# A change to a kernel

A Trainium2 kernel in raw Bass. Each change is traced through the code before it is run; then its result is given, and at the end why.

## The inputs

From the reference program:

~~~python
kernel_name = 'mk_recurrent_d1_jaxref_r8_9f6400'
~~~

The reference program's inputs, by name, type and shape:

~~~text
L0_attn_x: float32 [8, 256, 256]
L0_attn_w_dq: float32 [192, 256]
L0_attn_w_uq: float32 [256, 192]
L0_attn_w_dkv: float32 [64, 256]
L0_attn_w_uk: float32 [256, 64]
L0_attn_w_uv: float32 [256, 64]
L0_attn_w_qr: float32 [1024, 192]
L0_attn_w_kr: float32 [1024, 256]
L0_attn_w_out: float32 [256, 256]
L0_ffn_Wq: float32 [256, 256]
L0_ffn_Wk: float32 [256, 256]
L0_ffn_Wv: float32 [256, 256]
L0_ffn_Wo: float32 [256, 256]
L0_ffn_w_ln1: float32 [256]
L0_ffn_w_ln2: float32 [256]
L0_ffn_Wr: float32 [8, 256]
L0_ffn_Wg: float32 [8, 512, 256]
L0_ffn_Wu: float32 [8, 512, 256]
L0_ffn_Wd: float32 [8, 256, 512]
~~~

## The kernel

This version passes the check below. Parts that the changes do not touch are left out, as marked.

~~~python
from contextlib import ExitStack
import numpy as np
import concourse.bass as bass
from concourse import mybir
F32 = mybir.dt.float32
F32R = mybir.dt.float32r
BF16 = mybir.dt.bfloat16
U32 = mybir.dt.uint32
ALU = mybir.AluOpType
ACT = mybir.ActivationFunctionType
AX = mybir.AxisListType
P = 128
B, S, E = 8, 256, 256
H, D, RD = 16, 16, 64
CQ, CKV = 192, 64
NE, FF = 8, 512
T = B * S
TT = T // P
ET = E // P
HW = RD + D
MROW = HW
G = 4
NG = H // G
PADV = 32
ST = 64
MROW2 = 3 * D
V1 = D
QC, KC, VC = 0, H * HW, 2 * H * HW
Q2C = VC + H * D
V2C = Q2C + 2 * H * D
WC = V2C + H * D
CH = G * HW
EPS = 1e-5
BIG = -1e30
IT = FF // P
TC = 512
NC = T // TC
WG, WU, WD = 0, ET * FF, 2 * ET * FF
WE = WD + IT * E
def wait(engine, semaphore, value):
    if not isinstance(value, int) or value > 0:
        engine.wait_ge(semaphore, value)
def build(nc, x, w_cols, w_dq, w_uqr, w_dkv, w_ukv, w_out, w_o, w_ln1, w_ln2, w_r, w_experts,
          cosines, sines, ident, mask, mask_t, experts_iota, out):
    ctx = ExitStack()
    with ctx:
        def sb(name, shape, dt=F32, stack=ctx):
            return stack.enter_context(nc.sbuf_tensor(name, shape, dt))
        def sem(name):
            return ctx.enter_context(nc.semaphore(name))
        xn = sb("xn", [P, TT, E])
        s_dram = nc.dram_tensor("mla_branch", (T, E), F32).ap()
        s_view = s_dram.rearrange("(t p) e -> p t e", p=P)
        idf = sb("idf", [P, P])
        ln2 = sb("ln2", [P, ET])
        wr = sb("wr", [P, ET, NE])
        rms1 = sb("rms1", [P, TT])
        mv = sb("mv", [P, TT, 2])
        stats = sb("stats", [P, TT, 6])
# ... lines 60 to 100 stand in the diff
        w_uqr_raw = sb("w_uqr_raw", [P, 2, H * HW], F32, prep)
        w_dq_raw = sb("w_dq_raw", [P, 2, E], F32, prep)
# ... lines 103 to 119 stand in the diff
        ixf = sb("ixf", [P, TT, 2], F32, moe)
        iot = sb("iot", [P, TT, NE], F32, moe)
        gate = sb("gate", [P, 4, TT], F32, moe)
        pick = sb("pick", [P, 2, TT, NE], F32, moe)
        cw = sb("cw", [P, NE, TT], F32, moe)
        sg = sb("sg", [P, 2, TC], F32, moe)
        hf = sb("hf", [P, 2, TC], F32, moe)
# ... lines 127 to 132 left out
        ps = [ctx.enter_context(nc.psum_tensor(f"ps{i}", [P, 512], F32)) for i in range(8)]
# ... lines 134 to 141 left out
        combh = sem("combined_high")
        combl = sem("combined_low")
        wfh = sem("direct_high")
        wdone = sem("direct_low")
# ... lines 146 to 153 stand in the diff
        rbd = sem("rms1_copied")
        tr0 = sem("xT_transposed")
        xthd = sem("xT_high")
        xtld = sem("xT_low")
# ... lines 158 to 171 left out
        pv1 = sem("mla_pv")
# ... lines 173 to 176 left out
        fb1 = sem("mla_heads_back")
        of1 = sem("mla_heads_back_kept")
        o1 = sem("mla_out")
# ... lines 180 to 182 left out
        y2d = sem("mha_qk_scaled")
        v2d = sem("mha_v_kept")
# ... lines 185 to 192 left out
        mte2 = sem("mha_max_kept")
# ... lines 194 to 204 left out
        x2d = sem("ffn_residual")
        st_c = sem("stats2_taken")
        st_d = sem("stats2_joined")
        ms2 = sem("mean_squares2")
        rm2 = sem("rms2_ready")
        xb2d = sem("x2_scaled")
        tr3 = sem("x2_transposed")
        ytd = sem("x2T_scaled")
        x2hd = sem("x2T_high")
        x2ld = sem("x2T_low")
        lgd = sem("router_logits")
        lgk = sem("logits_kept")
        top = sem("top2_found")
# ... lines 218 to 220 left out
        rawd = [sem("expert_loaded_even"), sem("expert_loaded_odd")]
        wehd = sem("expert_high")
        weld = sem("expert_low")
        gd = sem("hg_done")
        ud = sem("hu_done")
        sgd = sem("silu_done")
        hfd = sem("h_done")
        hhd = sem("h_high")
# ... lines 229 to 234 stand in the diff
        fin = sem("result_ready")
        s_out = sem("stored")
# ... lines 237 to 245 stand in the diff
        @block.sync
        def _(sp):
            for dst, src in ((w_dq_raw[0:P, 0, :], w_dq[0:P, :]), (w_dq_raw[0:CQ - P, 1, :], w_dq[P:CQ, :]),
                             (w_uqr_raw[0:P, 0, :], w_uqr[0:P, :]), (w_uqr_raw[0:CQ - P, 1, :], w_uqr[P:CQ, :]),
                             (w_dkv_raw[:, :], w_dkv), (w_ukv_raw[:, :], w_ukv)):
                sp.dma_start(dst, src).then_inc(s_lr, 16)
            for dst, src in ((w_cols_raw[:, :, :], w_cols.rearrange("(m p) n -> p m n", p=P)),
                             (ln1[:, :], w_ln1)):
                sp.dma_start(dst, src).then_inc(s_w, 16)
            for dst, src in ((ln2[:, :], w_ln2),
                             (wr[:, :, :], w_r.rearrange("(m p) n -> p m n", p=P)),
                             (wo1[:, :, :], w_out.rearrange("(m p) e -> p m e", p=P)),
                             (wo2[:, :, :], w_o.rearrange("(m p) e -> p m e", p=P))):
                sp.dma_start(dst, src).then_inc(s_c, 16)
# ... lines 260 to 281 stand in the diff
                for s in range(2):
                    sp.wait_ge(weld, 2 * i + s + 1)
                    sp.dma_start(raw[:, s, :],
                                 w_experts[bass.ds(2 * i + s + 2, 1), :, :].rearrange("o p n -> (o p) n")
                                 ).then_inc(rawd[s], 16)
            o_v = out.rearrange("(t p) e -> p t e", p=P)
            for j in range(TT // 4):
                sp.wait_ge(fin, j + 1)
                sp.dma_start(o_v[:, 4 * j:4 * j + 4, :], xr[:, 4 * j:4 * j + 4, :]).then_inc(s_out, 16)
            sp.wait_ge(s_out, 16 * (TT // 4))
        @block.gpsimd
        def _(pool):
# ... lines 294 to 298 left out
            nc.gpsimd.memset(qs[:, :, :].bitcast(F32), 0.0).then_inc(clear, 1)
            pool.wait_ge(clear, 1)
            nc.gpsimd.memset(v1[:, :, :, V1:V1 + 1], 1.0)
            nc.gpsimd.memset(v2[:, :, :, V1:V1 + 1], 1.0)
            nc.gpsimd.memset(tok[:, 1:4:2, :, MROW:MROW + 1], 1.0)
            nc.gpsimd.memset(ks[:, :, MROW2:MROW2 + 1].bitcast(F32), 1.0)
            nc.gpsimd.memset(qt2[:, :, :].bitcast(F32), 0.0).then_inc(clear, 1)
            pool.wait_ge(st_b, TT + 1)
# ... lines 307 to 321 stand in the diff
                    step_proj(i)
                if i >= 2 and (i - 2) % 9 != 8:
                    step_tr(i - 2, 8 * ((i - 2) // 9) + (i - 2) % 9)
                after.get(i, lambda: None)()
        @block.tensor
        def _(pe):
            def mm(o, a, m, start, stop, **k):
                return nc.tensor.matmul(o, a, m, start=start, stop=stop, skip_group_check=True, **k)
# ... lines 330 to 381 left out
            def close1(b):
                return project_heads(b, ov1, fa1, on1, fb1, of1, wo1, o1)
            def close2(b):
                return project_heads(b, ov2, fa2, on2, fb2, of2, wo2, o2)
# ... lines 386 to 393 left out
            def stage_p1(b, after):
# ... lines 395 to 505 left out
            def stage_t1(b, after):
# ... lines 507 to 510 left out
                heads(b, scores1, st1, ex1, pv1, ov1, v1, before_h0, lambda: wait(pe, x2d, b), max2(b), after)
            def stage_t2(b, max_head, after):
                def before_h0():
                    wait(pe, ex1, 16 * b + 16)
                    wait(pe, md2, 32 * b + 32)
                    wait(pe, v2d, b + 1)
                heads(b, scores2, st2, ex2, pv2, ov2, v2, before_h0, lambda: wait(pe, sd, b + 1), max_head, after)
# ... lines 518 to 522 left out
            pe.wait_ge(wdone, ET)
            def next_mha(b):
                return {2: lambda: project_v2(b), 6: lambda: project_qk2(b, 1)}
            def batch(b, first, more):
# ... lines 527 to 532 left out
                if more:
                    after1[10] = lambda: transpose_x(b + 1)
                stage_t1(b, after1)
                if more:
                    to_tokens, back, project = close1(b)
                    stage_p1(b + 1, {0: lambda: max_t(b, negm2, mx2, mtr2), 1: to_tokens, 4: back, 7: project,
                                     17: lambda: project_qk2(b + 1, 0)})
# ... lines 540 to 550 stand in the diff
                max1(0)(h)
                next_mha(0).get(h, lambda: None)()
            batch(0, True, True)
# ... lines 554 to 576 stand in the diff
                for w0, bank, done, free in ((WG, 0, gd, sgd), (WU, 2, ud, hfd)):
                    wait(pe, free, n - 1)
                    k = 0
                    for wt, xt in ((weh, x2h), (wel, x2h), (weh, x2l)):
                        for m in range(ET):
                            a = wt[:, s, w0 + m * FF + it * P:w0 + m * FF + (it + 1) * P]
                            i = mm(ps[bank + it % 2][:, :], a, xt[:, m, bass.ds(c * TC, TC)], k == 0, k == 5)
                            k += 1
                    i.then_inc(done, 1)
            def down(e, s, c, it):
                n = 16 * e + 4 * c + it
                pe.wait_ge(hld, n + 1)
                if it == 0:
                    wait(pe, yd, 4 * e + c)
                for t in range(TC // P):
                    o = ps[4 + t // 2][:, (t % 2) * E:(t % 2 + 1) * E]
                    for k, (a, m) in enumerate(((hh, weh), (hh, wel), (hl, weh))):
                        i = mm(o, a[:, it % 2, t * P:(t + 1) * P], m[:, s, WD + it * E:WD + (it + 1) * E],
# ... lines 595 to 613 stand in the diff
            with pe.Fori(1, NE // 2 - 1) as i:
                for s in range(2):
                    expert(2 * i + s, s, False, False)
            expert(NE - 2, 0, False, False)
            expert(NE - 1, 1, False, True)
        @block.scalar
        def _(act):
            def copy(o, a):
                return nc.scalar.activation(o, a, ACT.Copy)
            for j in range(2):
                t = slice(TT // 2 * j, TT // 2 * (j + 1))
                act.dma_start(xn[:, t, :], x.rearrange("(t p) e -> p t e", p=P)[:, t, :]).then_inc(s_x[j], 16)
# ... lines 626 to 629 left out
            def products_high(m):
                for c in range(NG + 1):
# ... lines 632 to 634 left out
                    if c < NG:
                        copy(wh[:, m, QC + c * CH:QC + (c + 1) * CH], o[:, 0:CH]).then_inc(combh, 1)
                    else:
                        copy(wh[:, m, KC:VC].rearrange("p (h c) -> p h c", h=H)[:, :, RD:HW],
                             o[:, 0:H * D].rearrange("p (h c) -> p h c", h=H))
                        copy(wh[:, m, VC:VC + H * D], o[:, H * D:2 * H * D]).then_inc(combh, 1)
            products_high(0)
            act.wait_ge(s_w, 16 * 2)
            for m in range(ET):
                copy(rope_part(wh, m), w_cols_raw[:, m, 0:H * RD].rearrange("p (h c) -> p h c", h=H)).then_inc(wfh, 1)
            products_high(1)
            for m in range(ET):
                nc.scalar.activation(wh[:, m, Q2C:WC], w_cols_raw[:, m, H * RD:], ACT.Copy,
                                     scale=ln1[:, m:m + 1]).then_inc(wfh, 1)
# ... lines 649 to 655 left out
            def keep_back(b, fb, of_, od):
                wait(act, fb, b + 1)
                copy(otf[:, :, :].rearrange("p e t -> p (e t)"), ps[6][:, :]).then_inc(of_, 1)
# ... lines 659 to 662 left out
            def stage_p1(b, after):
                if not isinstance(b, int) or b > 0:
                    max_t(b - 1, mt2, mtr2, md2, mte2, 32)
                wait(act, st1, 16 * b)
                wait(act, pv1, NG * b)
                def step_proj(i):
                    if i % 9 == 8:
                        wait(act, p1d, 18 * b + i + 1)
                        copy(v1[:, i // 9, :, 0:D],
                             ps[i % 2][:, 0:H * D].rearrange("p (h c) -> p h c", h=H)).then_inc(v1d, 1)
                def step_tr(i, n):
                    wait(act, tr1, 16 * b + n + 1)
                    g, tt = n % 8 // 2, n // 8
                    copy((qt, kt)[n % 2][:, G * g:G * (g + 1), tt * P:(tt + 1) * P],
                         ps[2 + n % 2][:, :].rearrange("p (h t) -> p h t", h=G)).then_inc(qke, 1)
                order(step_proj, step_tr, after)
# ... lines 679 to 692 left out
            def stage_p2(b, after):
                max_t(b, mt1, mtr1, md1, mte1, 16)
                wait(act, st2, 16 * b)
                for u in range(8):
# ... lines 697 to 702 left out
                    else:
                        copy(kt2[:, 4 * (u % 2):4 * (u % 2) + 4, t], a).then_inc(t2e, 1)
                    after.get(u, lambda: None)()
            def exps(b, st, ex_, pv, ov_, pv_before, fa_before, scale, after):
                pv_before()
                def keep(g):
                    if g == 0:
                        fa_before()
                    wait(act, pv, NG * b + g + 1)
                    copy(ov[:, g, :], ps[6 + g % 2][:, 0:S]).then_inc(ov_, 1)
                for h in range(H):
                    g = h // G
                    wait(act, st, 16 * b + h + 1)
                    if h % G == 0 and g >= 2:
                        wait(act, pv, NG * b + g - 1)
                    nc.scalar.activation(ex[:, h % (2 * G), :], ps[4 + h % 2][:, P:4 * P], ACT.Exp,
                                         scale=scale).then_inc(ex_, 1)
# ... lines 720 to 725 left out
            def batch(b, first, more):
                stage_p2(b, {} if first else {6: lambda: keep_back(b - 1, fb2, of2, o2)})
                after = {1: lambda: keep_v2(b)}
                if more:
                    after[11] = lambda: x_high(b + 1)
                exps(b, st1, ex1, pv1, ov1, lambda: wait(act, pv2, NG * b), lambda: wait(act, fa2, b),
                     float(HW) ** -0.5, after)
                if more:
                    stage_p1(b + 1, {4: lambda: keep_back(b, fb1, of1, o1)})
                    scale_qk2(b + 1, 0)
# ... lines 736 to 747 stand in the diff
            scale_qk2(0, 0)
            scale_qk2(0, 1)
            batch(0, True, True)
# ... lines 751 to 777 stand in the diff
                act.wait_ge(mud, j)
                nc.scalar.activation(gl[:, :, :], xn[:, 4 * j:4 * j + 4, :], ACT.Silu).then_inc(gld, 1)
        @block.vector
        def _(dve):
            def copy(o, a):
                return nc.vector.tensor_copy(o, a)
            def minus(o, a, b):
                return nc.vector.tensor_tensor(o, a, b.bitcast(F32), ALU.subtract)
            for j in range(2):
                dve.wait_ge(s_x[j], 16)
                with dve.Fori(TT // 8 * j, TT // 8 * (j + 1)) as i:
                    for t in range(4):
                        nc.vector.bn_stats(stats[:, bass.ds(4 * i + t, 1), :].rearrange("p o c -> p (o c)"),
                                           xn[:, bass.ds(4 * i + t, 1), :].rearrange("p o e -> p (o e)")
                                           ).then_inc(st_a, 1)
            dve.wait_ge(st_a, TT)
            for t in range(TT):
                nc.vector.bn_aggr(mv[:, t, :], stats[:, t, :]).then_inc(st_b, 1)
            dve.wait_ge(st_b, TT)
            nc.vector.tensor_scalar(msq[:, :], mv[:, :, 1], EPS, None, ALU.add).then_inc(st_b, 1)
            def products_low(m):
                for c in range(NG + 1):
# ... lines 800 to 802 left out
                    if c < NG:
                        cs = slice(QC + c * CH, QC + (c + 1) * CH)
                        minus(wl[:, m, cs], o[:, 0:CH], wh[:, m, cs]).then_inc(combl, 1)
                    else:
                        kh, kl = (a[:, m, KC:VC].rearrange("p (h c) -> p h c", h=H)[:, :, RD:HW] for a in (wh, wl))
                        minus(kl, o[:, 0:H * D].rearrange("p (h c) -> p h c", h=H), kh)
                        cs = slice(VC, VC + H * D)
                        minus(wl[:, m, cs], o[:, H * D:2 * H * D], wh[:, m, cs]).then_inc(combl, 1)
            products_low(0)
            dve.wait_ge(powd, 1)
            nc.vector.tensor_tensor(msq[:, :], mv[:, :, 1], rstd[:, :], ALU.mult).then_inc(msd, 1)
            dve.wait_ge(msd, 1)
            nc.vector.tensor_tensor(msq[:, :], msq[:, :], rstd[:, :], ALU.mult).then_inc(msd, 1)
# ... lines 816 to 822 stand in the diff
                      rope_part(wh, m)).then_inc(wdone, 1)
            products_low(1)
            def mha_weights_low():
                for m in range(ET):
                    dve.wait_ge(wfh, ET + m + 1)
                    nc.vector.scalar_tensor_tensor(out=wl[:, m, Q2C:WC], in0=w_cols_raw[:, m, H * RD:],
                                                   scalar=ln1[:, m:m + 1], in1=wh[:, m, Q2C:WC].bitcast(F32),
                                                   op0=ALU.mult, op1=ALU.subtract).then_inc(wdone, 1)
            def copy_batch(b):
                wait(dve, tr0, b)
                copy(xb[:, :, :], xn[:, bass.ds(2 * b, 2), :]).then_inc(xbd, 1)
            def copy_rms1(b):
                wait(dve, v2d, b)
                copy(rb[:, :], rms1[:, bass.ds(2 * b, 2)]).then_inc(rbd, 1)
            def close_heads(b, fa, rc, on_, od, keep):
                def normalise():
                    wait(dve, fa, b + 1)
                    for tt in range(2):
                        a = ps[6 + tt][:, :].rearrange("p (h c) -> p h c", h=H)
                        i = nc.vector.reciprocal(rec[:, tt, :], a[:, :, V1])
                    i.then_inc(rc, 1)
                    wait(dve, rc, b + 1)
                    for tt in range(2):
                        a = ps[6 + tt][:, :].rearrange("p (h c) -> p h c", h=H)
                        i = nc.vector.tensor_tensor(otk[:, tt, :, :], a[:, :, 0:D],
                                                    rec[:, tt, :].unsqueeze(2).broadcast_to([P, H, D]), ALU.mult)
                    i.then_inc(on_, 1)
                def kept():
                    wait(dve, od, b + 1)
                    keep(b)
# ... lines 853 to 859 left out
            def close1(b):
                return close_heads(b, fa1, rc1, on1, o1, keep_s)
            def close2(b):
                return close_heads(b, fa2, rc2, on2, o2, keep_x2)
# ... lines 864 to 867 left out
            def stage_p1(b, after):
                for n in range(16):
                    tt = n // 8
                    i = 9 * tt + n % 8
                    wait(dve, p1d, 18 * b + i + 1)
                    wait(dve, tr1, 16 * b + max(n - 3, 0))
                    wait(dve, tokd, 16 * b + max(n - 1, 0))
                    a = ps[i % 2][:, 0:CH].rearrange("p (h c) -> p h c", h=G)
                    nc.vector.tensor_tensor(tok[:, n % 4, :, 0:HW], a,
                                            cos_t[:, tt:tt + 1, :].broadcast_to([P, G, HW]), ALU.mult)
                    sw = a[:, :, 0:RD].rearrange("p h (s d) -> p h s d", s=2)[:, :, ::-1, :]
                    sn = sin_t[:, tt:tt + 1, :].broadcast_to([P, G, RD]).rearrange("p h (s d) -> p h s d", s=2)
                    nc.vector.tensor_tensor(swp[:, n % 2, :, :].rearrange("p h (s d) -> p h s d", s=2), sw, sn,
                                            ALU.mult).then_inc(roped, 1)
                    after.get(n, lambda: None)()
            def rounded(b, g):
                wait(dve, qke, 16 * b + 10 + 2 * (g // 2))
                wait(dve, m1d, 16 * b + 2 * max(g - 1, 0))
                copy(qr[:, g % 2, :, :], qt[:, 2 * g:2 * g + 2, :])
                copy(kr[:, g % 2, :, :], kt[:, 2 * g:2 * g + 2, :]).then_inc(rrd, 1)
# ... lines 888 to 905 left out
            def split2(b, tt, a):
                n = 4 * b + 2 * tt + a + 1
                wait(dve, y2d, 2 * b + tt + 1)
# ... lines 909 to 915 left out
                minus(o[:, :, low * D:(low + 1) * D], y, o[:, :, 0:D]).then_inc(s2d, 1)
            def odd_heads(b, u):
# ... lines 918 to 920 left out
                copy(qt2[ST:P, h0 + 1:h0 + 8:2, t],
                     ps[3 - u % 2][ST:P, :].rearrange("p (h t) -> p h t", h=4)).then_inc(t2o, 1)
            def batch(b, first, more):
                normalise, kept = ((lambda: None),) * 2 if first else close2(b - 1)
                wait(dve, st2, 16 * b)
                odd_heads(b, 0)
                odd_heads(b, 1)
                split2(b, 1, 0)
                normalise()
                split2(b, 1, 1)
# ... lines 931 to 936 stand in the diff
                    after[12] = lambda: x_low(b + 1)
                stage_m2(b, after)
                if more:
                    normalise, kept = close1(b)
                    stage_p1(b + 1, {1: normalise, 7: kept, 12: lambda: rounded(b + 1, 0),
# ... lines 942 to 1006 stand in the diff
                    nc.vector.max_index(ix[:, t, :], mx[:, t, :], lg[:, t, :]).then_inc(top, 1)
            def gates():
                dve.wait_ge(top, 2 * TT)
                nc.vector.tensor_tensor(gate[:, 0, :], mx[:, :, 1], mx[:, :, 0], ALU.subtract).then_inc(gch, 1)
                copy(ixf[:, :, :], ix[:, :, 0:2])
                dve.wait_ge(gch, 1)
                dve.wait_ge(gex, 1)
                nc.vector.tensor_scalar(gate[:, 0, :], gate[:, 1, :], 1.0, None, ALU.add).then_inc(gch, 1)
                dve.wait_ge(gch, 2)
                nc.vector.reciprocal(gate[:, 2, :], gate[:, 0, :]).then_inc(gch, 1)
# ... lines 1017 to 1023 stand in the diff
                    dve.wait_ge(gch, 5 + 2 * j)
                    nc.vector.tensor_tensor(pick[:, j, :, :], pick[:, j, :, :],
                                            gate[:, 2 + j, :].unsqueeze(2).broadcast_to([P, TT, NE]),
                                            ALU.mult).then_inc(gch, 1)
                    dve.wait_ge(gch, 6 + 2 * j)
                nc.vector.tensor_tensor(cw[:, :, :].rearrange("p n t -> p t n"), pick[:, 0, :, :], pick[:, 1, :, :],
                                        ALU.add).then_inc(cwd, 1)
                dve.wait_ge(cwd, 1)
            def product(n, it):
                dve.wait_ge(ud, n + 1)
                dve.wait_ge(sgd, n + 1)
                nc.vector.tensor_tensor(hf[:, it % 2, :], ps[2 + it % 2][:, :], sg[:, it % 2, :],
                                        ALU.mult).then_inc(hfd, 1)
                dve.wait_ge(hfd, n + 1)
                copy(hh[:, it % 2, :], hf[:, it % 2, :]).then_inc(hhd, 1)
                dve.wait_ge(hhd, n + 1)
                minus(hl[:, it % 2, :], hf[:, it % 2, :], hh[:, it % 2, :]).then_inc(hld, 1)
            def add_y(e, c):
                dve.wait_ge(dd, 16 * e + 4 * c + 4)
                for t in range(TC // P):
                    a = xn[:, bass.ds(4 * c + t, 1), :].rearrange("p o e -> p (o e)")
                    w_ = cw[:, bass.ds(e, 1), bass.ds(4 * c + t, 1)].rearrange("p a b -> p (a b)")
                    i = nc.vector.scalar_tensor_tensor(out=a, in0=ps[4 + t // 2][:, (t % 2) * E:(t % 2 + 1) * E],
                                                       scalar=w_, in1=a, op0=ALU.mult, op1=ALU.add)
                i.then_inc(yd, 1)
            def expert(e, s, final):
                def chunk(c, n):
                    for it in range(1, IT):
                        product(n + it, it)
                    if not (final and isinstance(c, int)):
# ... lines 1054 to 1060 stand in the diff
                else:
# ... lines 1062 to 1070 stand in the diff
                for s in range(2):
# ... lines 1072 to 1077 stand in the diff
                nc.vector.tensor_tensor(s_tok[:, t, :], s_tok[:, t, :], gl[:, :, :], ALU.mult).then_inc(mud, 1)
                dve.wait_ge(mud, j + 1)
                nc.vector.tensor_tensor(xr[:, t, :], xr[:, t, :], s_tok[:, t, :], ALU.add).then_inc(fin, 1)
def laid_out(f):
# ... lines 1082 to 1101 left out
    consts = dict(cosines=cosines, sines=sines, ident=np.eye(P), mask=mask, mask_t=mask.T,
                  experts_iota=np.broadcast_to(np.arange(NE), (P, TT, NE)))
# ... lines 1104 to 1120 left out
~~~

## The check

Each version is built for the chip and then run in the instruction-level simulator with its race detector on. The run must end, and the outputs must be finite and agree with the reference within bounds. A version can fail by a data race, a semaphore race, a deadlock, NaN or inf, wrong values, a read of memory that it has not written, or a refusal by the build. The simulator fills memory that was never written with NaN and refuses most reads of bytes that still belong to an earlier tile.

## Change 1, to the kernel above

~~~diff
--- before.py
+++ after.py
@@ -60,41 +60,27 @@
         msq = sb("msq", [P, TT])
         rstd = sb("rstd", [P, TT])
         mhalf = sb("mhalf", [P, TT])
-        att = ExitStack()
-        cos_t = sb("cos_t", [P, ET, HW], F32, att)
-        sin_t = sb("sin_t", [P, ET, RD], F32, att)
-        idb = sb("idb", [P, P], BF16, att)
-        maskb = sb("maskb", [P, 2, P], BF16, att)
-        wh = sb("wh", [P, ET, WC], F32R, att)
-        wl = sb("wl", [P, ET, WC], F32R, att)
-        wo1 = sb("wo1", [P, ET, E], F32, att)
-        wo2 = sb("wo2", [P, ET, E], F32, att)
-        ln1 = sb("ln1", [P, ET], F32, att)
-        xb = sb("xb", [P, 2, E], F32, att)
-        rb = sb("rb", [P, 2], F32, att)
-        xth = sb("xth", [P, ET, S], F32R, att)
-        xtl = sb("xtl", [P, ET, S], F32R, att)
-        tok = sb("tok", [P, 4, G, P], F32, att)
-        swp = sb("swp", [P, 2, G, RD], F32, att)
-        qr = sb("qr", [P, 2, 2, S], F32R, att)
-        kr = sb("kr", [P, 2, 2, S], F32R, att)
-        y2 = sb("y2", [P, 2, H, D], F32, att)
-        qs = sb("qs", [P, H, ST], F32R, att)
-        ks = sb("ks", [P, H, ST], F32R, att)
-        qt2 = sb("qt2", [P, H, S], F32R, att)
-        kt2 = sb("kt2", [P, H // 2, S], F32R, att)
-        v1 = sb("v1", [P, 2, H, PADV], F32, att)
-        v2 = sb("v2", [P, 2, H, PADV], F32, att)
-        ex = sb("ex", [P, 2 * G, 3 * P], F32, att)
-        ov = sb("ov", [P, NG, S], F32, att)
-        rec = sb("rec", [P, 2, H], F32, att)
-        otk = sb("otk", [P, 2, H, D], F32, att)
-        otf = sb("otf", [P, ET, S], F32, att)
-        s_b = sb("s_b", [P, 2, E], F32, att)
-        negm1 = sb("negm1", [P, 2, H], F32, att)
-        negm2 = sb("negm2", [P, 2, H], F32, att)
-        mt1 = sb("mt1", [H, S], F32, att)
-        mt2 = sb("mt2", [H, S], F32R, att)
+        early = ExitStack()
+        late = ExitStack()
+        cos_t = sb("cos_t", [P, ET, HW], F32, early)
+        sin_t = sb("sin_t", [P, ET, RD], F32, early)
+        wh = sb("wh", [P, ET, WC], F32R, early)
+        wl = sb("wl", [P, ET, WC], F32R, early)
+        ln1 = sb("ln1", [P, ET], F32, early)
+        xb = sb("xb", [P, 2, E], F32, early)
+        rb = sb("rb", [P, 2], F32, early)
+        xth = sb("xth", [P, ET, S], F32R, early)
+        xtl = sb("xtl", [P, ET, S], F32R, early)
+        tok = sb("tok", [P, 4, G, P], F32, early)
+        swp = sb("swp", [P, 2, G, RD], F32, early)
+        qr = sb("qr", [P, 2, 2, S], F32R, early)
+        kr = sb("kr", [P, 2, 2, S], F32R, early)
+        y2 = sb("y2", [P, 2, H, D], F32, early)
+        qs = sb("qs", [P, H, ST], F32R, early)
+        ks = sb("ks", [P, H, ST], F32R, early)
+        v1 = sb("v1", [P, 2, H, PADV], F32, early)
+        negm1 = sb("negm1", [P, 2, H], F32, early)
+        mt1 = sb("mt1", [H, S], F32, early)
         prep = ExitStack()
         mask_f = sb("mask_f", [P, 2, P], F32, prep)
         w_cols_raw = sb("w_cols_raw", [P, ET, H * RD + 3 * E], F32, prep)
@@ -103,17 +89,33 @@
         w_dkv_raw = sb("w_dkv_raw", [CKV, E], F32, prep)
         w_ukv_raw = sb("w_ukv_raw", [CKV, 2 * H * D], F32, prep)
         prep.close()
-        qt = sb("qt", [P, H, S], F32, att)
-        kt = sb("kt", [P, H, S], F32, att)
-        att.close()
+        qt = sb("qt", [P, H, S], F32, early)
+        kt = sb("kt", [P, H, S], F32, early)
+        idb = sb("idb", [P, P], BF16, late)
+        maskb = sb("maskb", [P, 2, P], BF16, late)
+        wo1 = sb("wo1", [P, ET, E], F32, late)
+        wo2 = sb("wo2", [P, ET, E], F32, late)
+        qt2 = sb("qt2", [P, H, S], F32R, late)
+        kt2 = sb("kt2", [P, H // 2, S], F32R, late)
+        v2 = sb("v2", [P, 2, H, PADV], F32, late)
+        ex = sb("ex", [P, 2 * G, 3 * P], F32, late)
+        ov = sb("ov", [P, NG, S], F32, late)
+        rec = sb("rec", [P, 2, H], F32, late)
+        otk = sb("otk", [P, 2, H, D], F32, late)
+        otf = sb("otf", [P, ET, S], F32, late)
+        s_b = sb("s_b", [P, 2, E], F32, late)
+        negm2 = sb("negm2", [P, 2, H], F32, late)
+        mt2 = sb("mt2", [H, S], F32R, late)
+        late.close()
+        early.close()
         moe = ExitStack()
         raw = sb("raw", [P, 2, WE], F32, moe)
         weh = sb("weh", [P, 2, WE], F32R, moe)
         wel = sb("wel", [P, 2, WE], F32R, moe)
         x2h = sb("x2h", [P, ET, T], F32R, moe)
         x2l = sb("x2l", [P, ET, T], F32R, moe)
-        xb2 = sb("xb2", [P, 4, E], F32, moe)
-        yt = sb("yt", [P, 4, ET, P], F32, moe)
+        xb2 = sb("xb2", [P, 2, E], F32, moe)
+        yt = sb("yt", [P, 2, ET, P], F32, moe)
         lg = sb("lg", [P, TT, NE], F32, moe)
         mx = sb("mx", [P, TT, NE], F32, moe)
         ix = sb("ix", [P, TT, NE], U32, moe)
@@ -146,8 +148,7 @@
         st_a = sem("stats_taken")
         st_b = sem("stats_joined")
         powd = sem("rstd_ready")
-        xnd = sem("xn_first_batch_ready")
-        xnp = sem("xn_ready")
+        xnd = sem("xn_ready")
         msd = sem("mean_squares")
         rmd = sem("rms1_ready")
         xbd = sem("batch_copied")
@@ -229,6 +230,7 @@
         hld = sem("h_low")
         dd = sem("down_done")
         yd = sem("y_added")
+        iotd = sem("iota_loaded")
         xrd = sem("x_again")
         gld = sem("ffn_silu")
         mud = sem("branches_multiplied")
@@ -237,9 +239,11 @@
         last = B - 1
         N_DIRECT = 2 * ET
         N_COMB = ET * (NG + 1)
-        def normalised(engine, t):
-            return engine.tensor_scalar(xn[:, t, :], xn[:, t, :], mv[:, t, 0:1], rstd[:, t:t + 1],
-                                        ALU.subtract, ALU.mult)
+        EARLY = TT - 2
+        ROUTED = (slice(0, EARLY), slice(EARLY, TT))
+        def normalised(t):
+            return nc.vector.tensor_scalar(xn[:, t, :], xn[:, t, :], mv[:, t, 0:1], rstd[:, t:t + 1],
+                                           ALU.subtract, ALU.mult)
         def rope_part(w, m):
             return w[:, m, KC:VC].rearrange("p (h c) -> p h c", h=H)[:, :, 0:RD]
         block = ctx.enter_context(nc.Block())
@@ -260,22 +264,30 @@
             def row1(b):
                 sp.wait_ge(mte1, b + 1)
                 sp.dma_start(qt[MROW:MROW + 1, :, :], mt1[:, :]).then_inc(md1, 16)
-            with sp.Fori(0, B) as b:
-                row1(b)
+            def row2(b):
                 sp.wait_ge(mte2, b + 1)
                 for e in range(2):
                     r = ST * e + MROW2
                     sp.dma_start(qt2[r:r + 1, e:H:2, :].bitcast(F32),
                                  mt2[e * H // 2:(e + 1) * H // 2, :].bitcast(F32)).then_inc(md2, 16)
+            def store_s(b):
                 sp.wait_ge(sd, b + 1)
                 sp.dma_start(s_view[:, bass.ds(2 * b, 2), :], s_b[:, :, :]).then_inc(sst, 16)
+            with sp.Fori(0, last) as b:
+                row1(b)
+                row2(b)
+                store_s(b)
+            row1(last)
+            row2(last)
+            def load(e, s):
+                sp.dma_start(raw[:, s, :], w_experts[e, :, :]).then_inc(rawd[s], 16)
+            sp.wait_ge(pv1, NG * B)
+            load(0, 0)
+            sp.dma_start(iot[:, :, :], experts_iota).then_inc(iotd, 16)
+            load(1, 1)
+            store_s(last)
             sp.wait_ge(x2d, B)
             sp.wait_ge(sst, 16 * B)
-            def load(e, s):
-                sp.dma_start(raw[:, s, :], w_experts[e, :, :]).then_inc(rawd[s], 16)
-            load(0, 0)
-            load(1, 1)
-            sp.dma_start(iot[:, :, :], experts_iota).then_inc(xrd, 16)
             sp.dma_start(xr[:, :, :], x.rearrange("(t p) e -> p t e", p=P)).then_inc(xrd, 16)
             sp.dma_start(s_tok[:, :, :], s_view).then_inc(xrd, 16)
             with sp.Fori(0, NE // 2 - 1) as i:
@@ -307,15 +319,14 @@
             nc.gpsimd.tensor_tensor(rstd[:, :], msq[:, :], mhalf[:, :], ALU.pow).then_inc(powd, 1)
             pool.wait_ge(msd, 3)
             nc.gpsimd.tensor_tensor(rms1[:, :], msq[:, :], mhalf[:, :], ALU.pow).then_inc(rmd, 1)
-            for t in range(2, TT):
-                normalised(nc.gpsimd, t).then_inc(xnp, 1)
             with pool.Fori(0, B) as b:
                 for n in range(2 * 2 * NG):
                     pool.wait_ge(roped, 16 * b + n + 1)
                     t = tok[:, n % 4, :, 0:RD]
                     nc.gpsimd.tensor_tensor(t, t, swp[:, n % 2, :, :], ALU.add).then_inc(tokd, 1)
-            pool.wait_ge(ms2, 2)
-            nc.gpsimd.tensor_tensor(rstd[:, :], msq[:, :], mhalf[:, :], ALU.pow).then_inc(rm2, 1)
+            for k, t in enumerate(ROUTED):
+                pool.wait_ge(ms2, 2 * k + 2)
+                nc.gpsimd.tensor_tensor(rstd[:, t], msq[:, t], mhalf[:, t], ALU.pow).then_inc(rm2, 1)
         def order(step_proj, step_tr, after):
             for i in range(2 * 9 + 2):
                 if i < 18:
@@ -540,11 +551,33 @@
                     stage_t2(b, max1(b + 1), next_mha(b + 1))
                 else:
                     max_t(b, negm2, mx2, mtr2)
-                    for step in close1(b):
-                        step()
-                    stage_t2(b, lambda h: None, {})
-                    for step in close2(b):
-                        step()
+                    closing = dict(zip((0, 3, 5), close1(b)))
+                    def between(h):
+                        if h < EARLY:
+                            route_transpose(h)
+                        if 1 <= h <= EARLY:
+                            route_logits(h - 1)
+                        closing.get(h, lambda: None)()
+                    stage_t2(b, lambda h: None, {h: lambda h=h: between(h) for h in range(H)})
+            def route_bank(t):
+                return ps[t % 4] if t < EARLY else ps[6 + t % 2]
+            def route_transpose(t):
+                wait(pe, xb2d, t + 1)
+                if t == 0:
+                    wait(pe, mte2, B)
+                    wait(pe, y2d, 2 * B)
+                    wait(pe, v2d, B)
+                if t < EARLY:
+                    wait(pe, lgk, t - 3)
+                for e in range(ET):
+                    i = nc.tensor.transpose(route_bank(t)[:, e * P:(e + 1) * P], xb2[:, t % 2, e * P:(e + 1) * P],
+                                            idf[:, :])
+                i.then_inc(tr3, 1)
+            def route_logits(t):
+                wait(pe, ytd, t + 1)
+                for e in range(ET):
+                    i = mm(route_bank(t)[:, E:E + NE], yt[:, t % 2, e, :], wr[:, e, :], e == 0, e == ET - 1)
+                i.then_inc(lgd, 1)
             transpose_x(0)
             stage_p1(0, {17: lambda: project_qk2(0, 0)})
             for h in range(H):
@@ -554,23 +587,6 @@
             with pe.Fori(1, last) as b:
                 batch(b, False, True)
             batch(last, False, False)
-            pe.wait_ge(x2d, B)
-            def route(i):
-                for s in range(4):
-                    wait(pe, xb2d, 4 * i + s + 1)
-                    wait(pe, ytd, 4 * (i - 1) + s + 1)
-                    for e in range(ET):
-                        t = nc.tensor.transpose(ps[s][:, e * P:(e + 1) * P], xb2[:, s, e * P:(e + 1) * P], idf[:, :])
-                    t.then_inc(tr3, 1)
-                for s in range(4):
-                    wait(pe, ytd, 4 * i + s + 1)
-                    wait(pe, lgk, 4 * (i - 1) + s + 1)
-                    for e in range(ET):
-                        t = mm(ps[4 + s][:, 0:NE], yt[:, s, e, :], wr[:, e, :], e == 0, e == ET - 1)
-                    t.then_inc(lgd, 1)
-            route(0)
-            with pe.Fori(1, TT // 4) as i:
-                route(i)
             def gate_up(e, s, c, it):
                 n = 16 * e + 4 * c + it
                 pe.wait_ge(weld, e + 1)
@@ -595,19 +611,29 @@
                                it == 0 and k == 0 and t % 2 == 0, it == IT - 1 and k == 2)
                 i.then_inc(dd, 1)
             def expert(e, s, first, final):
-                def chunk(c, nxt):
+                def chunk(c, nxt, after):
                     for it in range(1, IT):
                         gate_up(e, s, c, it)
                         down(e, s, c, it - 1)
+                        after.get(it, lambda: None)()
                     nxt()
                     down(e, s, c, IT - 1)
                 if first:
-                    chunk(0, lambda: gate_up(e, s, 1, 0))
+                    def last_transposes():
+                        for t in range(EARLY, TT):
+                            route_transpose(t)
+                    def last_logits():
+                        for t in range(EARLY, TT):
+                            route_logits(t)
+                    chunk(0, lambda: gate_up(e, s, 1, 0), {2: last_transposes, 3: last_logits})
+                    pe.wait_ge(x2ld, TT)
                 with pe.Fori(1 if first else 0, NC - 1) as c:
-                    chunk(c, lambda: gate_up(e, s, c + 1, 0))
-                chunk(NC - 1, (lambda: None) if final else (lambda: gate_up(e + 1, 1 - s, 0, 0)))
-            pe.wait_ge(x2ld, TT)
-            pe.wait_ge(lgk, TT)
+                    chunk(c, lambda: gate_up(e, s, c + 1, 0), {})
+                chunk(NC - 1, (lambda: None) if final else (lambda: gate_up(e + 1, 1 - s, 0, 0)), {})
+            for step in close2(last):
+                step()
+            pe.wait_ge(x2ld, EARLY)
+            pe.wait_ge(lgk, EARLY)
             gate_up(0, 0, 0, 0)
             expert(0, 0, True, False)
             expert(1, 1, False, False)
@@ -736,12 +762,24 @@
                     after = {7: lambda: scale_qk2(b + 1, 1)}
                 else:
                     max_t(b, mt2, mtr2, md2, mte2, 32)
-                    keep_back(b, fb1, of1, o1)
-                    after = {}
+                    after = {h: lambda h=h: scaled(h) for h in range(EARLY)}
+                    def scaled3():
+                        scaled(3)
+                        keep_back(b, fb1, of1, o1)
+                    after[3] = scaled3
                 exps(b, st2, ex2, pv2, ov2, lambda: wait(act, pv1, NG * b + NG), lambda: wait(act, fa1, b + 1),
                      float(D) ** -0.5, after)
                 if not more:
                     keep_back(b, fb2, of2, o2)
+            def scaled(t):
+                wait(act, tr3, t + 1)
+                wait(act, lgd, t - 1)
+                wait(act, x2ld, t - 1)
+                o = ps[t % 4] if t < EARLY else ps[6 + t % 2]
+                for e in range(ET):
+                    a = nc.scalar.activation(yt[:, t % 2, e, :], o[:, e * P:(e + 1) * P], ACT.Copy,
+                                             scale=ln2[:, e:e + 1])
+                a.then_inc(ytd, 1)
             x_high(0)
             act.wait_ge(wdone, N_DIRECT)
             stage_p1(0, {})
@@ -751,27 +789,22 @@
             with act.Fori(1, last) as b:
                 batch(b, False, True)
             batch(last, False, False)
-            def scaled(i):
-                for s in range(4):
-                    wait(act, tr3, 4 * i + s + 1)
-                    wait(act, lgd, 4 * (i - 1) + s + 1)
-                    wait(act, x2ld, 4 * (i - 1) + s + 1)
-                    for e in range(ET):
-                        a = nc.scalar.activation(yt[:, s, e, :], ps[s][:, e * P:(e + 1) * P], ACT.Copy,
-                                                 scale=ln2[:, e:e + 1])
-                    a.then_inc(ytd, 1)
-            scaled(0)
-            with act.Fori(1, TT // 4) as i:
-                scaled(i)
+            def silu(n, it):
+                wait(act, gd, 4 * n + it + 1)
+                wait(act, hfd, 4 * n + it - 1)
+                nc.scalar.activation(sg[:, it % 2, :], ps[it % 2][:, :], ACT.Silu).then_inc(sgd, 1)
+            def silus(n):
+                for it in range(IT):
+                    silu(n, it)
+            for it in range(3):
+                silu(0, it)
+            for t in range(EARLY, TT):
+                scaled(t)
+            silu(0, 3)
             act.wait_ge(gch, 1)
             nc.scalar.activation(gate[:, 1, :], gate[:, 0, :], ACT.Exp).then_inc(gex, 1)
-            def silus(n):
-                for it in range(IT):
-                    wait(act, gd, 4 * n + it + 1)
-                    wait(act, hfd, 4 * n + it - 1)
-                    nc.scalar.activation(sg[:, it % 2, :], ps[it % 2][:, :], ACT.Silu).then_inc(sgd, 1)
-            silus(0)
-            with act.Fori(1, NE * NC) as n:
+            silus(1)
+            with act.Fori(2, NE * NC) as n:
                 silus(n)
             for j in range(TT // 4):
                 act.wait_ge(yd, NE * NC - (TT // 4) + j + 1)
@@ -816,7 +849,7 @@
             dve.wait_ge(msd, 2)
             nc.vector.tensor_scalar(msq[:, :], msq[:, :], EPS, None, ALU.add).then_inc(msd, 1)
             for t in range(2):
-                normalised(nc.vector, t).then_inc(xnd, 1)
+                normalised(t).then_inc(xnd, 1)
             for m in range(ET):
                 dve.wait_ge(wfh, m + 1)
                 minus(rope_part(wl, m), w_cols_raw[:, m, 0:H * RD].rearrange("p (h c) -> p h c", h=H),
@@ -931,6 +964,10 @@
                 odd_heads(b, 4)
                 odd_heads(b, 5)
                 after = {2: kept}
+                if not first:
+                    after[4] = lambda: stats_x2(b - 1)
+                if not more:
+                    after[8] = lambda: mean_squares2(0)
                 if more:
                     after[7] = lambda: copy_batch(b + 1)
                     after[8] = lambda: copy_rms1(b + 1)
@@ -942,65 +979,75 @@
                                      14: lambda: rounded(b + 1, 1)})
                     stage_m1(b + 1, {1: lambda: split2(b + 1, 0, 0), 3: lambda: split2(b + 1, 0, 1)})
                 else:
-                    for step in (*close1(b), *close2(b)):
-                        step()
+                    dve.wait_ge(pv1, NG * B)
+                    normalise, kept = close1(b)
+                    scale_tokens(0)
+                    scale_tokens(1)
+                    normalise()
+                    for t in range(EARLY):
+                        keep_columns(t)
+                        keep_logits(t)
+                        if t + 2 < EARLY:
+                            scale_tokens(t + 2)
+                        if t == 4:
+                            kept()
+            def stats_x2(b):
+                dve.wait_ge(x2d, b + 1)
+                for t in range(2):
+                    nc.vector.bn_stats(stats[:, bass.ds(2 * b + t, 1), :].rearrange("p o c -> p (o c)"),
+                                       xn[:, bass.ds(2 * b + t, 1), :].rearrange("p o e -> p (o e)")).then_inc(st_c, 1)
+            def mean_squares2(k):
+                t = ROUTED[k]
+                dve.wait_ge(st_c, t.stop)
+                for i in range(t.start, t.stop):
+                    nc.vector.bn_aggr(mv[:, i, :], stats[:, i, :]).then_inc(st_d, 1)
+                dve.wait_ge(st_d, t.stop)
+                nc.vector.tensor_tensor(msq[:, t], mv[:, t, 0], mv[:, t, 0], ALU.mult).then_inc(ms2, 1)
+                dve.wait_ge(ms2, 2 * k + 1)
+                nc.vector.scalar_tensor_tensor(out=msq[:, t], in0=msq[:, t], scalar=EPS, in1=mv[:, t, 1],
+                                               op0=ALU.add, op1=ALU.add).then_inc(ms2, 1)
+            def scale_tokens(t):
+                wait(dve, rm2, 1 if t < EARLY else 2)
+                wait(dve, tr3, t - 1)
+                nc.vector.tensor_scalar(xb2[:, t % 2, :], xn[:, t, :], rstd[:, t:t + 1], None,
+                                        ALU.mult).then_inc(xb2d, 1)
+            def keep_columns(t):
+                wait(dve, ytd, t + 1)
+                cs = slice(t * P, (t + 1) * P)
+                copy(x2h[:, :, cs], yt[:, t % 2, :, :]).then_inc(x2hd, 1)
+                wait(dve, x2hd, t + 1)
+                minus(x2l[:, :, cs], yt[:, t % 2, :, :], x2h[:, :, cs]).then_inc(x2ld, 1)
+            def keep_logits(t):
+                wait(dve, lgd, t + 1)
+                o = ps[t % 4] if t < EARLY else ps[6 + t % 2]
+                copy(lg[:, t, :], o[:, E:E + NE]).then_inc(lgk, 1)
             dve.wait_ge(xnd, 2)
             dve.wait_ge(clear, 2)
             copy_batch(0)
             x_low(0)
             mha_weights_low()
-            stage_p1(0, {12: lambda: rounded(0, 0), 14: lambda: rounded(0, 1)})
+            later = {n: lambda n=n: normalised(n + 2).then_inc(xnd, 1) for n in range(TT - 2)}
+            stage_p1(0, {**later, TT - 2: lambda: rounded(0, 0), TT - 1: lambda: rounded(0, 1)})
             dve.wait_ge(rmd, 1)
             copy_rms1(0)
-            dve.wait_ge(xnp, TT - 2)
+            dve.wait_ge(xnd, TT)
             stage_m1(0, {1: lambda: split2(0, 0, 0), 3: lambda: split2(0, 0, 1)})
             batch(0, True, True)
             with dve.Fori(1, last) as b:
                 batch(b, False, True)
             batch(last, False, False)
-            def split_expert(e, s):
+            def expert_high(e, s):
                 wait(dve, rawd[s], 8 * e + 16 - 8 * s)
                 wait(dve, dd, 16 * (e - 1))
                 copy(weh[:, s, :], raw[:, s, :]).then_inc(wehd, 1)
+            def expert_low(e, s):
                 wait(dve, wehd, e + 1)
                 minus(wel[:, s, :], raw[:, s, :], weh[:, s, :]).then_inc(weld, 1)
-            dve.wait_ge(x2d, B)
-            with dve.Fori(0, TT // 4) as j:
-                for t in range(4):
-                    nc.vector.bn_stats(stats[:, bass.ds(4 * j + t, 1), :].rearrange("p o c -> p (o c)"),
-                                       xn[:, bass.ds(4 * j + t, 1), :].rearrange("p o e -> p (o e)")).then_inc(st_a, 1)
-            dve.wait_ge(st_a, 2 * TT)
-            for t in range(TT):
-                nc.vector.bn_aggr(mv[:, t, :], stats[:, t, :]).then_inc(st_c, 1)
-            dve.wait_ge(st_c, TT)
-            nc.vector.tensor_tensor(msq[:, :], mv[:, :, 0], mv[:, :, 0], ALU.mult).then_inc(ms2, 1)
-            dve.wait_ge(ms2, 1)
-            nc.vector.scalar_tensor_tensor(out=msq[:, :], in0=msq[:, :], scalar=EPS, in1=mv[:, :, 1],
-                                           op0=ALU.add, op1=ALU.add).then_inc(ms2, 1)
-            split_expert(0, 0)
-            dve.wait_ge(rm2, 1)
-            def scale_tokens(i):
-                for s in range(4):
-                    wait(dve, tr3, 4 * (i - 1) + s + 1)
-                    nc.vector.tensor_scalar(xb2[:, s, :], xn[:, bass.ds(4 * i + s, 1), :].rearrange("p o e -> p (o e)"),
-                                            rstd[:, bass.ds(4 * i + s, 1)], None, ALU.mult).then_inc(xb2d, 1)
-            def keep_columns(i):
-                for s in range(4):
-                    wait(dve, ytd, 4 * i + s + 1)
-                    t = bass.ds((4 * i + s) * P, P)
-                    copy(x2h[:, :, t], yt[:, s, :, :]).then_inc(x2hd, 1)
-                    wait(dve, x2hd, 4 * i + s + 1)
-                    minus(x2l[:, :, t], yt[:, s, :, :], x2h[:, :, t]).then_inc(x2ld, 1)
-                for s in range(4):
-                    wait(dve, lgd, 4 * i + s + 1)
-                    copy(lg[:, bass.ds(4 * i + s, 1), :].rearrange("p o n -> p (o n)"),
-                         ps[4 + s][:, 0:NE]).then_inc(lgk, 1)
-            scale_tokens(0)
-            with dve.Fori(1, TT // 4) as i:
-                scale_tokens(i)
-                keep_columns(i - 1)
-            keep_columns(TT // 4 - 1)
+            def split_expert(e, s):
+                expert_high(e, s)
+                expert_low(e, s)
             def top_two(tiles):
+                dve.wait_ge(lgk, tiles.stop)
                 for t in tiles:
                     nc.vector.max(mx[:, t, :], lg[:, t, :]).then_inc(top, 1)
                     dve.wait_ge(top, 2 * t + 1)
@@ -1017,7 +1064,7 @@
                 dve.wait_ge(gch, 3)
                 nc.vector.tensor_tensor(gate[:, 3, :], gate[:, 1, :], gate[:, 2, :], ALU.mult).then_inc(gch, 1)
                 dve.wait_ge(gch, 4)
-                dve.wait_ge(xrd, 48)
+                dve.wait_ge(iotd, 16)
                 for j in range(2):
                     nc.vector.tensor_tensor(pick[:, j, :, :], iot[:, :, :],
                                             ixf[:, :, j:j + 1].broadcast_to([P, TT, NE]), ALU.is_equal).then_inc(gch, 1)
@@ -1054,7 +1101,8 @@
                         product(n + IT, 0)
                     add_y(e, c)
                 if not final:
-                    chunk(0, 16 * e)
+                    if not isinstance(e, int) or e > 0:
+                        chunk(0, 16 * e)
                     split_expert(e + 1, 1 - s)
                     with dve.Fori(1, NC) as c:
                         chunk(c, 16 * e + 4 * c)
@@ -1062,9 +1110,28 @@
                     with dve.Fori(0, NC - 1) as c:
                         chunk(c, 16 * e + 4 * c)
                     chunk(NC - 1, 16 * e + 4 * (NC - 1))
-            top_two(range(TT))
+            normalise, kept = close2(last)
+            expert_high(0, 0)
+            normalise()
+            expert_low(0, 0)
+            kept()
+            stats_x2(last)
+            mean_squares2(1)
+            product(0, 0)
+            for t in range(EARLY, TT):
+                scale_tokens(t)
+            product(1, 1)
+            top_two(range(EARLY))
+            product(2, 2)
+            for t in range(EARLY, TT):
+                keep_columns(t)
+            product(3, 3)
+            for t in range(EARLY, TT):
+                keep_logits(t)
+            top_two(range(EARLY, TT))
             gates()
-            product(0, 0)
+            product(4, 0)
+            add_y(0, 0)
             expert(0, 0, False)
             expert(1, 1, False)
             with dve.Fori(1, NE // 2 - 1) as i:
@@ -1072,6 +1139,7 @@
                     expert(2 * i + s, s, False)
             expert(NE - 2, 0, False)
             expert(NE - 1, 1, True)
+            dve.wait_ge(xrd, 32)
             for j in range(TT // 4):
                 t = slice(4 * j, 4 * j + 4)
                 dve.wait_ge(gld, j + 1)
~~~

### Trace

1. The hunks, in order.
 - Allocation: `att` becomes `early` plus `late`. `prep` now starts after `mt1`; `qt`, `kt` follow, then `late`. `moe` reuses the base of `early`. `xb2`, `yt` shrink to 2 slots.
 - Semaphores: `xnp` goes, `iotd` comes, `xnd` counts 16.
 - SP: the last batch is peeled; `raw` and `iot` load after `pv1 >= NG*B`.
 - Pool: normalising is dropped; two `pow` calls over `ROUTED`.
 - PE: routing of tokens 0..13 goes into `stage_t2(last)` on ps0..3, tokens 14, 15 into expert 0 on ps6/7. `close1` moves to h=0,3,5 and `close2` to just before the experts.
 - Act: `scaled` inside `exps`; the first silus are peeled.
 - DVE: `stats_x2`, `mean_squares2`, per-token routing, an interleaved first chunk; `iotd` replaces part of `xrd`.

2. Layout in bytes from the start of `early`. cos_t 640 and sin_t 512 give 1152; wh and wl are 2*3584*4=28672 each, giving 58496. ln1, xb, rb, xth, xtl reach about 64656; tok 72848; swp 74896; qr, kr 83088; y2 85136; qs, ks 93328; v1 97424; negm1, mt1 98576; qt 114960; kt 131344. `late` follows. `prep` totals 1024+8192+10240+2048+1024+2048=24576, below the 32768 of qt and kt, so it touches no `late` buffer. The attention total is unchanged and `moe` shrinks by 4096.

3. `moe` over the same bytes: raw 0..24576, weh ..49152, wel ..73728, x2h ..90112, x2l ..106496, xb2 ..108544, yt ..110592, lg, mx, ix, ixf ..112256, iot ..112768, gate, pick, cw ..114560, sg, hf ..122752. Lines 127 to 132 are left out; two more 4096-byte buffers would end at 130944.

4. Does the early `raw` load hit live data? It covers cos_t, sin_t and wh. The last batch's projections are issued in `stage_p1` and `next_mha(b+1)`, before `stage_t1(last)`. TensorE matmuls complete in program order, so `sp.wait_ge(pv1, NG * B)` covers them. `iot` covers qt: scores1 precede pv1, and `row1(last)` completed through md1 before those scores. Ordered.

5. xb2, yt and lg cover qt. DVE runs `dve.wait_ge(pv1, NG*B)` before `scale_tokens(0)`, and ytd follows from it. x2h covers swp, qr, kr, y2, qs, ks; x2l covers ks, v1, negm1, mt1, qt. Their readers, among them the m1 products, the stage-P2 transposes, pv1, max1 and the row1 DMA, are all ahead of pv1. `xr` may reach `late`, but its load waits `x2d >= B` and `sst >= 16*B`.

6. x2 statistics. `stats_x2(b-1)` runs in batches 1..7, so st_c reaches 14 in batch 7 at after[4]; `mean_squares2(0)` at after[8] waits 14. `after[2]=kept` raised x2d to 7 first. st_d 14, ms2 1 then 2, Pool writes rstd[:,0:14], rm2=1. `mean_squares2(1)`: st_c 16, ms2 3 then 4, rm2=2. Slices are disjoint. `mv` and `rstd` are overwritten only after all `normalised` calls.

7. First normalisation: `later` has n=0..13, tokens 2..15, so xnd reaches 16 and `dve.wait_ge(xnd, TT)` is met. `rounded(0,0)` at n=14 waits qke 10 and `rounded(0,1)` at n=15 waits 12. Both come from transposes of tokens already rotated, with DVE not needed further.

8. Banks in T2: scores use 4/5, pv2 uses 6/7, routing 0..3. `route_transpose(0)` waits mte2, y2d and v2d for all batches; max products were consumed before `max_t`. Later reuse: t=4 waits `lgk >= 1`, the read of bank 0's logits. Logits sit in columns 256..263 of the transposed bank; their start clears bits and not data, as the PSUM page of the Trainium skill says, and ytd shows the transposes were already read.

9. Two-slot buffers. xb2: t=2 waits tr3 1. yt: t=2 waits lgd 1 and x2ld 1, which covers both readers of slot 0. t=13 waits 12 each. These match the slot distance of two.

10. Is there a cycle in T2? h=0: transpose(0), then to_tokens; DVE scaled tokens 0 and 1, then `normalise()` waits fa1. h=3: transpose(3) needs xb2d 4, made at DVE t=1, which needs lgd 2 from h=2. Then `back`; Act after[3] runs `scaled(3)` (tr3 4, already issued) and `keep_back`. h=5: transpose(5) from DVE t=3, logits(4), project. DVE t=4 waits lgd 5, scales 6, then `kept()`. h=13: transpose(13), logits(12); h=14: logits(13). No cycle in the printed lines.

11. Open point: pv2 waits `sd >= B` inside `heads`, whose body is left out. If its first PV came before after[5], PE would wait for a store it has not fed. Printed lines allow later: `ex` holds 8 heads, and Act first waits for pv2 group 0 at h=8. Nothing printed shows a fault.

12. Tail. DVE: `expert_high(0,0)`, normalise, low, kept, stats. `close2(last)` on PE needs only these, Act's `ov2` copies and Act's keep_back. PE waits x2ld 14 and lgk 14 before writing ps0/ps2, and `gate_up` of c=0 reads tokens 0..3 only.

13. Expert 0, chunk 0. PE: gate_up(0), (1), down(0) needs product 0; gate_up(2), down(1) needs product(1,1), after scale_tokens(14,15), whose tr3 14 is already met. after[2]: transposes 14, 15 into ps6/7, free since `kept`, which preceded xb2d 15. gate_up(3), down(2) needs product(2,2). Act: silus 0..2, scaled(14) (lgd 13, x2ld 13), scaled(15) (14, 14), silu 3. DVE: keep_columns, product 3, keep_logits from after[3]. No wait points backwards.

14. Then `gates()`: gch 1 leads to Act's Exp after silu 3; Act goes on to silus(1). `product(4,0)` needs gate_up n=4 and sgd 5; `add_y(0,0)` needs dd 4. `expert(0)` skips chunk 0, whose four products and one add have been done, as has `product(0, 0)`, so n=5 follows in c=1. PE waits x2ld 16 before the Fori that reaches tokens 12..15.

15. Semaphores: iotd 16 has one increment; xrd 32 now covers two DMAs with a full wait, so the shared count is safe. `xr` and `s_tok` are first read after it. rawd formulas are unchanged: 16 for each first load. add_y(0,0) changes xn tokens 0..3, all routed by then.

16. Operand check: Pool touches only SBUF; Act and DVE read PSUM as fp32; each DVE instruction has at most one PSUM tensor input. Both slices of `ROUTED` are plain column slices.

17. Weighing: no printed line leads to a fault. The riskiest new access is the `raw` load over cos_t and wh during T2, closed by `sp.wait_ge(pv1, NG * B)`. The remaining doubt is the hidden place of the first pv2 product against after[5]. The forecast is a pass.

Verdict before the run: it passes the check (chance of passing: 77 in 100).

### Result

The version passed the check.

## Why change 1 passed

A near version failed with a data race:

~~~text
RaceCondition: Single-core race (core 0)
READ(lg) without proper synchronization with prior op WRITE(lg) which is DVE instruction #1337, but this READ is only synchronized with DVE instructions through #1335.
Prior Instruction I-6884 : DVE TensorCopy wait:S[router_logits]>=15 out=[dt.float32@lg_set+112:[[128, 128], [1, 8]]] in=[dt.float32@ps6_set+256:[[512, 128], [1, 8]]]  update:S[logits_kept]++1
Current Instruction I-6887 : DVE Max out=[dt.float32@mx_set+112:[[128, 128], [1, 8]]] in=[dt.float32@lg_set+112:[[128, 128], [1, 8]]]  update:S[top2_found]++1
~~~

From that version to this one:

~~~diff
--- before.py
+++ after.py
@@ -1048,4 +1048,5 @@
                 expert_low(e, s)
             def top_two(tiles):
+                dve.wait_ge(lgk, tiles.stop)
                 for t in tiles:
                     nc.vector.max(mx[:, t, :], lg[:, t, :]).then_inc(top, 1)
~~~

The easiest break was the second `top_two`. `keep_logits(14)` and `keep_logits(15)` write `lg` on DVE, and `top_two(range(EARLY, TT))` reads it next on the same engine. The line that keeps this right is `dve.wait_ge(lgk, tiles.stop)`: with `tiles.stop` 16, both copies must have completed.

The near version differs only by lacking that line. Its message names the `Max` at `lg_set+112`, and 112/8 is token 14. It reads what the TensorCopy #1337 wrote, while ordered only through #1335. That bound is likely the `hh` copy, the last DVE instruction waited for in `product(3, 3)` (`dve.wait_ge(hhd, n + 1)`). The `hl` subtraction and the token 14 copy follow it. Inside `top_two`, the first wait on `top` comes only after the first `max`.

The old code called `top_two(range(TT))`. Token 0's copy was long covered by later waits, and the waits on `top` covered the last tokens before their turn. Splitting the call removed that distance. The early call is also covered by `pe.wait_ge(lgk, EARLY)`, which precedes the `gate_up` that `product(0, 0)` waits for.

The rule, from the message and the Trainium skill's VectorE page, is that issue order on one engine does not make a read after a write safe.

The trace in hindsight. The forecast was right, but no step tests the deciding line. Step 13 orders `keep_logits` against PE, and step 14 goes on to `gates()`; neither asks what orders `lg` before `nc.vector.max`. Step 17 therefore names another access as riskiest.

Step 2 is false: "1024+8192+10240+2048+1024+2048=24576". `w_cols_raw` is 2*(1024+768)*4 = 14336 bytes, so `prep` is 30720, still below 32768.

Step 7 is false: "`rounded(0,1)` at n=15 waits 12". With g=1, `10 + 2 * (g // 2)` is 10.

Step 11 rested on the left-out body of `heads`, and step 3 partly on left-out buffers. The pass settles both doubts for the simulator only; a chip was not run.

To carry over. When a loop over tiles is split or moved next to its producer on VectorE, check that its first read has a wait or an explicit drain covering the write it reads, since waits inside the loop start too late.
